# A change to a kernel

A Trainium2 kernel in raw Bass. Each change is traced through the code before it is run; then its result is given, and at the end why.

## The inputs

The reference program's inputs, by name, type and shape:

~~~text
x: float32 [4, 512, 256]
ctx_1024: float32 [4, 64, 256]
L0_attn_q_weight: float32 [256, 16, 16]
L0_attn_v_weight: float32 [256, 16, 16]
L0_attn_out_w: float32 [256, 256]
L0_attn_out_b: float32 [256]
L0_xattn_Wq: float32 [256, 1024]
L0_xattn_bq: float32 [1024]
L0_xattn_Wk: float32 [256, 1024]
L0_xattn_bk: float32 [1024]
L0_xattn_Wv: float32 [256, 1024]
L0_xattn_bv: float32 [1024]
L0_xattn_Wo: float32 [1024, 256]
L0_xattn_bo: float32 [256]
L0_ffn_Ws: float32 [256, 8]
L0_ffn_bs: float32 [8]
L0_ffn_W1: float32 [8, 256, 1024]
L0_ffn_b1: float32 [8, 1024]
L0_ffn_W2: float32 [8, 1024, 256]
L0_ffn_b2: float32 [8, 256]
~~~

## The kernel

This version passes the check below. Parts that the changes do not touch are left out, as marked.

~~~python
def build_program(nc, A, out):
    import concourse.bass as bass
    from concourse import mybir
    from concourse.alu_op_type import AluOpType as ALU
    from contextlib import ExitStack
    import numpy as np
    F32, F32R, BF16 = mybir.dt.float32, mybir.dt.float32r, mybir.dt.bfloat16
    I32, U32 = mybir.dt.int32, mybir.dt.uint32
    ACT = mybir.ActivationFunctionType
    AX = mybir.AxisListType
    P = 128
    T, B, D = A["x"].shape
    ROWS = T * B
    NT = ROWS // P
    NJ = B // P
    MC = D // P
    HS = A["L0_attn_q_weight"].shape[1]
    HD = D // HS
    CB, CK, _ = A["ctx_1024"].shape
    HX = 16
    DK = A["L0_xattn_Wq"].shape[1] // HX
    HK = HX * CK
    NC = HX * DK // P
    E = A["L0_ffn_Ws"].shape[1]
    CAP = ROWS // E
    F = A["L0_ffn_W1"].shape[2]
    FC = F // P
    NH = CAP // P
# ... lines 29 to 34 stand in the diff
    out_rows = out.rearrange("t (j p) d -> p (t j) d", p=P)
    out_flat = out.rearrange("t b d -> (t b) d")
    xn3_dram = nc.dram_tensor("xn3_rows", (ROWS, D), F32, kind="Internal").ap()
    xn3_tiles = xn3_dram.rearrange("(i p) d -> p i d", p=P)
    ctx_rows = A["ctx_1024"].rearrange("b k d -> (b k) d").rearrange("(a p) d -> p a d", p=P)
    chunked = lambda w: w.rearrange("(c p) n -> p c n", p=P)
    wq_s = chunked(A["L0_attn_q_weight"].rearrange("m h d -> m (h d)"))
    wv_s = chunked(A["L0_attn_v_weight"].rearrange("m h d -> m (h d)"))
    ow_s = chunked(A["L0_attn_out_w"])
    class At:
# ... lines 45 to 49 left out
        def within(self, count):
            return not isinstance(self.n, int) or 0 <= self.n < count
# ... lines 52 to 60 left out
    def wait(eng, sem, value):
        if isinstance(value, int) and value <= 0:
            return
        eng.wait_ge(sem, value)
    class Order:
        def __init__(self, eng, sem):
            self.eng, self.sem, self.base, self.k = eng, sem, 0, 0
        def __call__(self, ins):
            self.k += 1
            ins.then_inc(self.sem, 1)
            self.eng.wait_ge(self.sem, self.base + self.k)
        def enter(self, i, links):
            self.before, self.links = self.base + self.k, links
            self.base, self.k = self.before + i * links, 0
        def leave(self, rounds):
            assert self.k == self.links, f"{self.k} links in the loop's body"
            self.base, self.k = self.before + rounds * self.links, 0
    ctx = ExitStack()
    with ctx:
        sem = lambda name: ctx.enter_context(nc.semaphore(name))
        def region(tensors, stack=None):
            got = [(stack or ctx).enter_context(nc.sbuf_tensor(n, s, d)) for n, s, d in tensors]
            return got if len(got) > 1 else got[0]
# ... lines 84 to 93 left out
        ident, mask16 = region([("ident", [P, P], F32), ("mask16", [P, P], F32)])
        blk_ones, blk_tri = region([("blk_ones", [P, P], BF16), ("blk_tri", [P, P], BF16)])
        ones_row = region([("ones_row", [33, P], F32R)])
        neg_half = region([("neg_half", [P, NT], F32)])
        eps_col = region([("eps_col", [P, 1], F32)])
        bias_cols, b1_cols = region([("bias_cols", [P, 3 * NC], F32), ("b1_cols", [P, E * FC], F32)])
        bo_bc, ws_sb, bs_bc = region([("bo_bc", [P, D], F32), ("ws_sb", [P, MC, E], F32), ("bs_bc", [P, E], F32)])
        stats, mv, rstd = region([("stats", [P, NT, 6], F32), ("mv", [P, NT, 2], F32), ("rstd", [P, NT], F32)])
        nmean = region([("nmean", [P, NT], F32)])
# ... lines 103 to 110 stand in the diff
            [("X", [P, NT, D], F32)],
            [("onehot", [P, 2, P, NT], BF16), ("iota_rep", [P, P, NT], BF16), ("xg", [P, 2, NH, D], F32)])
        (bias_row,), (h_hi, h_lo) = overlay(
            [("bias_row", [33, CB, HK], F32R)],
            [("h_hi", [P, FC, CAP], F32R), ("h_lo", [P, FC, CAP], F32R)])
        (G_hi, G_lo), (W1s, W2s) = overlay(
            [("G_hi", [P, CB, MC, HK], F32R), ("G_lo", [P, CB, MC, HK], F32R)],
            [("W1s", [P, 4, MC, F], F32), ("W2s", [P, 4, FC, D], F32)])
        (H_hi, H_lo), attn, (W1_hi, W1_lo, W2_hi, W2_lo) = overlay(
# ... lines 120 to 129 left out
            [("W1_hi", [P, 2, MC, F], F32R), ("W1_lo", [P, 2, MC, F], F32R),
             ("W2_hi", [P, 2, FC, D], F32R), ("W2_lo", [P, 2, FC, D], F32R)])
        (xn1, xnT, q, dif0, sq, acc, wqa, wva, owa, owT, Nw, MTs, dist, ex, den, rden, Wk, ctx_sb,
         bias_raw, b1_raw, ones_raw, bq_wide, outb_bc, Wq) = attn
        dif = [dif0[:], Wq[:].rearrange("p a n -> p (a n)")[:, 0:NP * D].rearrange("p (a n) -> p a n", a=NP)]
        (WqT, mixT, gap, ctxT, Wv, Wo), late, ffn = overlay(
            [("WqT", [P, NC, D], F32), ("mixT", [P, MC, T, P], F32), ("gap", [P, 2 * D], F32),
             ("ctxT", [P, MC, CB * CK], F32), ("Wv", [P, MC, HK], F32),
             ("Wo", [P, NC, D], F32)],
            [("prob", [P, 2, HX, CK], F32), ("xn2", [P, 2, D], F32), ("xT_hi", [P, 2, MC, P], F32R),
# ... lines 140 to 153 stand in the diff
        ld = {n: sem(f"ld_{n}") for n in ("cols", "ctx", "wqa", "attw", "outb", "small", "wq", "wk", "wv")}
        xn3_stored = sem("xn3_stored")
        x2_stored = sem("x2_stored")
        ident_ready, consts_ready, ones_ready = sem("ident_ready"), sem("consts_ready"), sem("ones_ready")
        pool_order, dve_order, act_order = sem("pool_order"), sem("dve_order"), sem("act_order")
        full = [sem(f"full{b}") for b in range(8)]
        cols_ready, ctxT_ready, owT_ready, MT_ready, Nw_ready = (
            sem(n) for n in ("cols_ready", "ctxT_ready", "owT_ready", "MT_ready", "Nw_ready"))
        WqT_ready, bq_wide_ready, kv_zero, kv_ready = (
            sem(n) for n in ("WqT_ready", "bq_wide_ready", "kv_zero", "kv_ready"))
        G_hi_ready, G_ready, brow_hi_ready, brow_ready = (
            sem(n) for n in ("G_hi_ready", "G_ready", "brow_hi_ready", "brow_ready"))
        H_hi_ready, H_ready = sem("H_hi_ready"), sem("H_ready")
        var1_ready, rstd1_ready, xn1_ready, xnT_ready, q_ready = (
            sem(n) for n in ("var1_ready", "rstd1_ready", "xn1_ready", "xnT_ready", "q_ready"))
        dif_ready, sq_ready, dist_ready, ex_ready, weighted, summed, scaled, mixed, mixT_ready = (
            sem(n) for n in ("dif_ready", "sq_ready", "dist_ready", "ex_ready", "weighted", "summed", "scaled",
                             "mixed", "mixT_ready"))
        xb_ready, x1_ready, var2_ready, rstd2_ready = (
            sem(n) for n in ("xb_ready", "x1_ready", "var2_ready", "rstd2_ready"))
# ... lines 174 to 206 left out
        def bank_free(what):
# ... lines 208 to 210 left out
            return banks[b]
        def bank_full(eng, what):
            b, n, _ = where[what]
            eng.wait_ge(full[b], n + 1)
            return banks[b]
# ... lines 216 to 219 left out
        raw = lambda ap: ap.bitcast(F32)
        def bias_load(eng, k, name):
            eng.dma_start(bias_raw[k * NC:(k + 1) * NC, :], A[name].rearrange("(c p) -> c p", p=P)).then_inc(ld["cols"], 16)
        def row_broadcast(ap, n):
            return ap.rearrange("(a n) -> a n", a=1).to_broadcast([P, n])
        def sp_part1(sp):
            def load_x(j):
                sp.dma_start(X[:, j::NJ, :], x_rows[:, j::NJ, :]).then_inc(ld_x[j], 16)
            load_x(0)
            sp.dma_start(wqa[:], wq_s).then_inc(ld["wqa"], 16)
            load_x(1)
            sp.dma_start(ctx_sb[:], ctx_rows).then_inc(ld["ctx"], 16)
            sp.dma_start(owa[:], ow_s).then_inc(ld["attw"], 16)
            sp.dma_start(wva[:], wv_s).then_inc(ld["attw"], 16)
            sp.dma_start(Wq[:], chunked(A["L0_xattn_Wq"])).then_inc(ld["wq"], 16)
            sp.dma_start(Wk[:], chunked(A["L0_xattn_Wk"])).then_inc(ld["wk"], 16)
            load_x(2)
            load_x(3)
            sp.dma_start(Wv[:], chunked(A["L0_xattn_Wv"])).then_inc(ld["wv"], 16)
            sp.dma_start(Wo[:], chunked(A["L0_xattn_Wo"])).then_inc(xn3_stored, 16)
        def pool_constants(pool, order):
# ... lines 241 to 244 left out
            g.affine_select(out=ident[:], in_=ident[:], compare_op=ALU.not_equal, fill=1.0, base=0,
                            pattern=[[-1, P]], channel_multiplier=1).then_inc(ident_ready, 1)
        def pool_tables(pool, order):
# ... lines 248 to 250 left out
            order(g.affine_select(out=m16, in_=m16, compare_op=ALU.is_ge, fill=0.0, base=0,
                                  pattern=[[-HD, P // HD], [0, HD]], channel_multiplier=1))
            order(g.affine_select(out=m16, in_=m16, compare_op=ALU.is_ge, fill=0.0, base=HD - 1,
                                  pattern=[[HD, P // HD], [0, HD]], channel_multiplier=-1))
            order(g.memset(blk_ones[:], 1.0))
            b16 = blk_ones[:].rearrange("p (a n) -> p a n", n=NT)
            order(g.affine_select(out=b16, in_=b16, compare_op=ALU.is_ge, fill=0.0, base=0,
                                  pattern=[[-NT, E], [0, NT]], channel_multiplier=1))
            order(g.affine_select(out=b16, in_=b16, compare_op=ALU.is_ge, fill=0.0, base=NT - 1,
                                  pattern=[[NT, E], [0, NT]], channel_multiplier=-1))
            order(g.affine_select(out=blk_tri[:], in_=blk_ones[:], compare_op=ALU.is_gt, fill=0.0, base=0,
                                  pattern=[[1, P]], channel_multiplier=-1))
# ... lines 263 to 270 stand in the diff
            def inverse_std(tiles, var_ready, n, done):
                pool.wait_ge(var_ready, n)
                order(g.tensor_scalar(rstd[:, tiles], mv[:, tiles, 1], EPS, None, ALU.add))
                k = len(range(*tiles.indices(NT)))
                order(g.tensor_tensor(rstd[:, tiles], rstd[:, tiles], neg_half[:, 0:k], ALU.pow))
                order(g.tensor_tensor(nmean[:, tiles], mv[:, tiles, 0], rstd[:, tiles], ALU.mult))
                g.tensor_scalar(nmean[:, tiles], nmean[:, tiles], -1.0, None, ALU.mult).then_inc(done, 1)
# ... lines 278 to 281 left out
            for s in range(NJ):
                if s >= 1:
                    pool.wait_ge(scaled, s)
                    g.tensor_tensor(acc[:], acc[:], q[:, (s - 1) % 2], ALU.add).then_inc(mixed, 1)
# ... lines 286 to 288 left out
                g.tensor_tensor(X[:, s::NJ, :], X[:, s::NJ, :],
                                outb_bc[:].unsqueeze(1).to_broadcast([P, T, D]), ALU.add).then_inc(xb_ready, 1)
# ... lines 291 to 296 left out
        def pair_sums(eng, w, order):
            order(eng.tensor_tensor(acc[:, 0:2, :], w[:, 0:2, :], w[:, 3:5, :], ALU.add))
            order(eng.tensor_tensor(acc[:, 2:4, :], w[:, 1:3, :], w[:, 3:5, :], ALU.add))
            order(eng.tensor_tensor(acc[:, 1:3, :], acc[:, 1:3, :], w[:, 0:3:2, :], ALU.subtract))
            return eng.tensor_tensor(acc[:, 0:4:3, :], acc[:, 0:4:3, :], w[:, 5:6, :].to_broadcast([P, 2, D]), ALU.add)
        def act_part1(act, order):
# ... lines 303 to 311 left out
            def xnT_evac(j):
                for m in range(MC):
                    ps = bank_full(act, f"T{j}{m}")
                    a.activation(xnT[:, m], v3(ps[:], T), ACT.Copy).then_inc(xnT_ready, 1)
            def q_evac(j, *halves):
                if j >= 2:
                    act.wait_ge(mixed, j - 1)
                for m in halves or range(2):
                    ps = bank_full(act, f"q{j}{m}")
                    a.activation(q[:, j % 2, 2 * m:2 * m + 2], v3(ps[:], 2), ACT.Copy).then_inc(q_ready, 1)
            def WqT_evac(k):
                ps = bank_full(act, f"WqT{k}")
                a.activation(WqT[:, 2 * k:2 * k + 2], v3(ps[:], 2), ACT.Copy).then_inc(WqT_ready, 1)
# ... lines 325 to 334 left out
            def G_evac(c):
                for m in range(MC):
                    ps = bank_full(act, f"G{c}{m}")
                    a.activation(G_hi[:, :, m, c * P:(c + 1) * P], v3(ps[:], CB), ACT.Copy,
                                 scale=DK ** -0.5).then_inc(G_hi_ready, 1)
                ps = bank_full(act, f"brow{c}")
                a.activation(bias_row[:, :, c * P:(c + 1) * P], v3(ps[0:33, :], CB), ACT.Copy,
# ... lines 342 to 345 left out
            act.dma_start(b1_raw[:], A["L0_ffn_b1"].rearrange("e (c p) -> (e c) p", p=P)).then_inc(ld["cols"], 16)
            act.dma_start(outb_bc[:], row_broadcast(A["L0_attn_out_b"], D)).then_inc(ld["outb"], 16)
            act.dma_start(bo_bc[:], row_broadcast(A["L0_xattn_bo"], D)).then_inc(ld["small"], 16)
            act.dma_start(bs_bc[:], row_broadcast(A["L0_ffn_bs"], E)).then_inc(ld["small"], 16)
            act.dma_start(ws_sb[:], chunked(A["L0_ffn_Ws"])).then_inc(ld["small"], 16)
# ... lines 351 to 353 left out
            a.activation(ctxT[:], v3(ps[:], MC), ACT.Copy).then_inc(ctxT_ready, 1)
# ... lines 355 to 357 left out
            a.activation(owT[:], v3(ps[:], MC), ACT.Copy).then_inc(owT_ready, 1)
            ps = bank_full(act, "cols")
            a.activation(bias_cols[:], ps[:, 0:3 * NC], ACT.Copy).then_inc(cols_ready, 1)
            a.activation(b1_cols[:], ps[:, 32:32 + E * FC], ACT.Copy).then_inc(cols_ready, 1)
            WqT_evac(0)
            ps = bank_full(act, "N")
            a.activation(Nw[:], v3(ps[:], MC), ACT.Copy).then_inc(Nw_ready, 1)
            for k in range(1, NC // 2):
                WqT_evac(k)
            for s in range(NJ + 1):
# ... lines 368 to 387 left out
                if s >= 1:
                    for m in range(MC):
                        ps = bank_full(act, f"M{s - 1}{m}")
                        a.activation(mixT[:, m], v3(ps[:], T), ACT.Copy).then_inc(mixT_ready, 1)
# ... lines 392 to 395 left out
        def dve_part1(dve, order):
            v = nc.vector
            def statistics(j, var_ready):
                for t in range(T):
                    ins = v.bn_stats(stats[:, t * NJ + j, :], X[:, t * NJ + j, :])
                order(ins)
                for t in range(T):
                    ins = v.bn_aggr(mv[:, t * NJ + j, :], stats[:, t * NJ + j, :])
                ins.then_inc(var_ready, 1)
            def low_parts(c):
                for m in range(MC):
# ... lines 407 to 409 left out
                    v.scalar_tensor_tensor(out=G_lo[:, :, m, s], in0=v3(ps[:], CB), scalar=DK ** -0.5,
                                           in1=raw(G_hi[:, :, m, s]), op0=ALU.mult, op1=ALU.subtract).then_inc(G_ready, 1)
# ... lines 412 to 414 left out
                v.scalar_tensor_tensor(out=row, in0=v3(ps[32:33, :], CB), scalar=DK ** -0.5,
                                       in1=raw(row), op0=ALU.mult, op1=ALU.subtract).then_inc(brow_ready, 1)
            def add_residual(j):
                dve.wait_ge(xb_ready, j + 1)
                for m in range(2):
                    ps = bank_full(dve, f"y{j}{m}")
                    rows = X[:, 2 * m * NJ + j:(2 * m + 1) * NJ + j + 1:NJ, :]
                    v.tensor_tensor(rows, v3(ps[:], 2), rows, ALU.add).then_inc(x1_ready, 1)
                dve.wait_ge(x1_ready, 2 * (j + 1))
                statistics(j, var2_ready)
            def scale(j):
                dve.wait_ge(summed, j + 1)
                v.tensor_tensor(by_head(acc[:]), by_head(acc[:]),
                                rden[:].rearrange("p a h -> p (a h)").unsqueeze(2).to_broadcast([P, T * HS, HD]),
                                ALU.mult).then_inc(scaled, 1)
            by_head = lambda ap: ap.rearrange("p a (h d) -> p (a h) d", d=HD)
            for j in range(2):
                dve.wait_ge(ld_x[j], 16)
# ... lines 433 to 439 stand in the diff
            dve.wait_ge(cols_ready, 1)
            v.tensor_copy(bq_wide[:], bias_cols[:, 0:NC].unsqueeze(2).to_broadcast([P, NC, 33])).then_inc(bq_wide_ready, 1)
            for s in range(NJ + 1):
                if s < NJ:
                    Q, w = q[:, s % 2], dif[s % 2]
                    dve.wait_ge(q_ready, 2 * (s + 1))
                    if s == 1:
                        dve.wait_ge(WqT_ready, NC // 2)
                    v.tensor_tensor(w[:, 0:3], Q[:, 1:4], Q[:, 0:3], ALU.subtract)
                    v.tensor_tensor(w[:, 3:5], Q[:, 2:4], Q[:, 0:2], ALU.subtract)
                    v.tensor_tensor(w[:, 5:6], Q[:, 3:4], Q[:, 0:1], ALU.subtract).then_inc(dif_ready, 1)
# ... lines 451 to 455 left out
                if s == NJ:
                    dve.wait_ge(scaled, NJ)
                    v.tensor_tensor(acc[:], acc[:], q[:, (NJ - 1) % 2], ALU.add).then_inc(mixed, 1)
                if s < NJ:
# ... lines 460 to 462 left out
                    v.tensor_reduce(dist[:].rearrange("p a h -> p (a h)"),
                                    sq[:].rearrange("p a (h d) -> p (a h) d", d=HD), AX.X, ALU.add).then_inc(dist_ready, 1)
# ... lines 465 to 468 left out
                    v.tensor_tensor(den[:, 0:2], ex[:, 0:2], ex[:, 3:5], ALU.add)
                    order(v.tensor_tensor(den[:, 2:4], ex[:, 1:3], ex[:, 3:5], ALU.add))
                    order(v.tensor_tensor(den[:, 1:3], den[:, 1:3], ex[:, 0:3:2], ALU.add))
                    order(v.tensor_tensor(den[:, 0:4:3], den[:, 0:4:3], ex[:, 5:6].to_broadcast([P, 2, HS]), ALU.add))
                    order(v.tensor_scalar(den[:], den[:], 1.0, None, ALU.add))
                    order(v.reciprocal(rden[:], den[:]))
                    order(v.tensor_scalar(rden[:, 2:4], rden[:, 2:4], -1.0, None, ALU.mult))
                    v.tensor_tensor(by_head(w), by_head(w),
                                    ex[:].rearrange("p a h -> p (a h)").unsqueeze(2).to_broadcast([P, NP * HS, HD]),
                                    ALU.mult).then_inc(weighted, 1)
# ... lines 479 to 594 left out
        LEAD_T, LEAD, LAG = 3, 2, 1
# ... lines 596 to 598 left out
        def run_steps(eng, step, order=None, links=0, before_0=None):
# ... lines 600 to 614 left out
        def pe_H(pe):
            t = nc.tensor
            pe.wait_ge(ld["wv"], 16)
            pe.wait_ge(xn3_stored, 16)
# ... lines 619 to 630 left out
        def act_H(act):
            a = nc.scalar
            for c in range(NC):
# ... lines 634 to 640 left out
                for m in range(2):
                    ps = bank_full(act, f"H{c}{m}")
                    a.activation(H_hi[:, 2 * m:2 * m + 2, c], v3(ps[:], 2), ACT.Copy).then_inc(H_hi_ready, 1)
        def dve_H(dve):
            for c in range(NC):
                for m in range(2):
                    ps = bank_full(dve, f"H{c}{m}")
                    dve.wait_ge(H_hi_ready, 2 * c + m + 1)
                    nc.vector.tensor_tensor(H_lo[:, 2 * m:2 * m + 2, c], v3(ps[:], 2), raw(H_hi[:, 2 * m:2 * m + 2, c]),
                                            ALU.subtract).then_inc(H_ready, 1)
        xn2_ready, xT_full, xT_hi_ready, xT_ready = (sem(n) for n in ("xn2_ready", "xT_full", "xT_hi_ready", "xT_ready"))
        scores_full, max_ready, shifted, exp_ready, rsum_ready, prob_ready = (
            sem(n) for n in ("scores_full", "max_ready", "shifted", "exp_ready", "rsum_ready", "prob_ready"))
        PT_full, PT_hi_ready, PT_ready = sem("PT_full"), sem("PT_hi_ready"), sem("PT_ready")
        x1b_ready, out_full, x2_ready, var3_ready, rstd3_ready, xn3_ready = (
            sem(n) for n in ("x1b_ready", "out_full", "x2_ready", "var3_ready", "rstd3_ready", "xn3_ready"))
        xn3T_full, xn3T_ready, logits_full = sem("xn3T_full"), sem("xn3T_ready"), sem("logits_full")
# ... lines 658 to 662 left out
        def pe_step(pe, k):
            t = nc.tensor
            nxt, new, cur, old = k + LEAD_T, k + LEAD, k, k + (-LAG)
# ... lines 666 to 696 left out
            if old.within(NT):
                s, n = old.slot, old.n
                pe.wait_ge(xn3_ready, n + 1)
                if nxt.within(NT):
                    pe.wait_ge(xT_ready, nxt.n + 1)
# ... lines 702 to 704 left out
            if cur.within(NT):
# ... lines 706 to 712 left out
                mm.then_inc(out_full, 1)
            if old.within(NT):
# ... lines 715 to 719 left out
                mm.then_inc(logits_full, 1)
        def act_step(act, k):
            a = nc.scalar
            nxt, new, cur, old = k + LEAD_T, k + LEAD, k, k + (-LAG)
            if nxt.within(NT):
                s, n = nxt.slot, nxt.n
                wait(act, xT_full, n - 1)
                a.activation(xn2[:, s], X[:, n, :], ACT.Identity, bias=nmean[:, bass.ds(n, 1)],
                             scale=rstd[:, bass.ds(n, 1)]).then_inc(xn2_ready, 1)
            if cur.within(NT):
                s, n = cur.slot, cur.n
                for g in range(2):
                    act.wait_ge(PT_full, 2 * n + g + 1)
                    a.activation(PT_hi[:, s, 4 * g:4 * g + 4], v3(banks[4 + g][:], 4), ACT.Copy).then_inc(PT_hi_ready, 1)
            if nxt.within(NT):
# ... lines 735 to 737 left out
                a.activation(xT_hi[:, s], v3(banks[6][:, 0:D], MC), ACT.Copy).then_inc(xT_hi_ready, 1)
            if old.within(NT):
                s, n = old.slot, old.n
                act.wait_ge(xn3T_full, n + 1)
                a.activation(xn3T[:, s], v3(banks[6][:, 0:D], MC), ACT.Copy).then_inc(xn3T_ready, 1)
# ... lines 743 to 746 left out
        def pool_step(pool, k, order):
            g = nc.gpsimd
            nxt, old, normed = k + LEAD_T, k + (-LAG), k + 1
# ... lines 750 to 754 left out
            if normed.within(NT):
                s, n = normed.slot, normed.n
                pool.wait_ge(rsum_ready, n + 1)
                g.tensor_tensor(prob[:, s], prob[:, s], rsum[:, s].unsqueeze(2).to_broadcast([P, HX, CK]),
                                ALU.mult).then_inc(prob_ready, 1)
            if nxt.within(NT):
                n = nxt.n
                pool.wait_ge(xn2_ready, n + 1)
                g.tensor_tensor(X[:, n, :], X[:, n, :], bo_bc[:], ALU.add).then_inc(x1b_ready, 1)
        def dve_step(dve, k, order):
            v = nc.vector
            nxt, new, cur, old, normed = k + LEAD_T, k + LEAD, k, k + (-LAG), k + 1
            if old.within(NT):
                s, n = old.slot, old.n
                dve.wait_ge(out_full, n + 1)
                dve.wait_ge(x1b_ready, n + 1)
                v.tensor_tensor(X[:, n, :], banks[7][:, 0:D], X[:, n, :], ALU.add).then_inc(x2_ready, 1)
# ... lines 772 to 775 left out
            if old.within(NT):
                last = v.bn_stats(stats3[:, s], X[:, n, :])
            if old.within(NT) or normed.within(NT):
                order(last)
            if normed.within(NT):
                v.reciprocal(rsum[:, normed.slot], sums[:, normed.slot]).then_inc(rsum_ready, 1)
            if old.within(NT):
                v.bn_aggr(mv3[:, s], stats3[:, s]).then_inc(var3_ready, 1)
            if cur.within(NT):
                s, n = cur.slot, cur.n
                for g in range(2):
                    dve.wait_ge(PT_hi_ready, 2 * n + g + 1)
                    c = slice(4 * g, 4 * g + 4)
                    v.tensor_tensor(PT_lo[:, s, c], v3(banks[4 + g][:], 4), raw(PT_hi[:, s, c]),
                                    ALU.subtract).then_inc(PT_ready, 1)
            if old.within(NT):
                s, n = old.slot, old.n
                dve.wait_ge(rstd3_ready, n + 1)
                dve.wait_ge(xn3_stored, 16 * n + 16)
                v.tensor_scalar(xn3[:, s], X[:, n, :], mv3[:, s, 0:1], rstd3[:, s:s + 1],
                                ALU.subtract, ALU.mult).then_inc(xn3_ready, 1)
            if nxt.within(NT):
                s, n = nxt.slot, nxt.n
                dve.wait_ge(xT_hi_ready, n + 1)
                v.tensor_tensor(xT_lo[:, s], v3(banks[6][:, 0:D], MC), raw(xT_hi[:, s]), ALU.subtract).then_inc(xT_ready, 1)
            if new.within(NT):
# ... lines 802 to 808 left out
                for g in range(2):
# ... lines 810 to 812 left out
                    ins = v.tensor_tensor(prob[:, s, hs], ps, mx[:, s, hs].unsqueeze(2).to_broadcast([P, 8, CK]),
                                          ALU.subtract)
                ins.then_inc(shifted, 1)
        def sp_part2(sp):
            for n in range(NT):
                sp.wait_ge(xn3_ready, n + 1)
                sp.wait_ge(xn3_stored, 16 * n + 16)
                sp.dma_start(xn3_tiles[:, n, :], xn3[:, n % 2]).then_inc(xn3_stored, 16)
                if n % NJ == NJ - 1:
                    sp.wait_ge(x2_ready, n + 1)
                    sp.dma_start(out_rows[:, n - NJ + 1:n + 1, :], X[:, n - NJ + 1:n + 1, :]).then_inc(x2_stored, 16)
        def pe_part2(pe):
# ... lines 825 to 827 left out
            pe.wait_ge(ones_ready, 1)
# ... lines 829 to 839 left out
        def pool_part2(pool, order):
            pool.wait_ge(ld["small"], 48)
            run_steps(pool, lambda k: pool_step(pool, k, order), order, NJ)
        logits_ready, shifted3, exp3_ready, probs_ready, keysT_full, count_full, count_ready, trial_ready = (
            sem(n) for n in ("logits_ready", "shifted3", "exp3_ready", "probs_ready", "keysT_full", "count_full",
                             "count_ready", "trial_ready"))
# ... lines 846 to 852 stand in the diff
            order(v.tensor_tensor(logits[:], v3(banks[6][:, D:D + NT * E], NT),
                                  bs_bc[:].unsqueeze(1).to_broadcast([P, NT, E]), ALU.add))
            order(v.tensor_reduce(rowmax[:], logits[:], AX.X, ALU.max))
            v.tensor_tensor(logits[:], logits[:], rowmax[:].unsqueeze(2).to_broadcast([P, NT, E]),
                            ALU.subtract).then_inc(shifted3, 1)
            dve.wait_ge(exp3_ready, 1)
            order(v.tensor_reduce(rowmax[:], logits[:], AX.X, ALU.add))
# ... lines 860 to 879 stand in the diff
            order(v.tensor_scalar(eq[:], keys[:], t_f, None, ALU.is_equal))
            v.tensor_tensor_scan(rank_gt[:], ones_f[:], gt[:], 0.0, ALU.mult, ALU.add)
            order(v.tensor_tensor_scan(rank_eq[:], ones_f[:], eq[:], 0.0, ALU.mult, ALU.add))
            v.tensor_copy(cnt[:, 0:1], rank_gt[:, P - 1:P])
            v.tensor_copy(cnt[:, 1:2], rank_eq[:, P - 1:P]).then_inc(ranks_ready, 1)
            dve.wait_ge(offsets_full, 1)
            order(v.tensor_copy(offs[:, 0:3], banks[1][:, 8:11]))
            order(v.tensor_tensor(offs[:, 1:2], offs[:, 1:2], offs[:, 2:3], ALU.add))
            v.scalar_tensor_tensor(out=rank_gt[:], in0=rank_gt[:], scalar=offs[:, 0:1], in1=gt[:], op0=ALU.add, op1=ALU.mult)
            order(v.scalar_tensor_tensor(out=rank_eq[:], in0=rank_eq[:], scalar=offs[:, 1:2], in1=eq[:],
                                         op0=ALU.add, op1=ALU.mult))
            v.tensor_tensor(keys[:], rank_gt[:], rank_eq[:], ALU.add).then_inc(pos_ready, 1)
            dve.wait_ge(posT_full, 1)
            posT = v3(banks[0][:, 0:P], E)
            order(v.tensor_scalar(second[:], posT, P + 0.5, None, ALU.is_ge))
            order(v.scalar_tensor_tensor(out=posm[:], in0=second[:], scalar=-float(P), in1=posT, op0=ALU.mult, op1=ALU.add))
            dve.wait_ge(vals_split, 1)
            both = second[:].unsqueeze(3).to_broadcast([P, E, NT, NV])
            order(v.tensor_tensor(vals_h[:, :, :, 1], vals[:], both, ALU.mult))
            v.tensor_tensor(vals_h[:, :, :, 0], vals[:], vals_h[:, :, :, 1], ALU.subtract).then_inc(vals_ready, 1)
# ... lines 900 to 905 stand in the diff
            pool.wait_ge(out_full, NT)
            g.iota(iota_rep[:], pattern=[[1, P], [0, NT]], base=1, channel_multiplier=0,
                   allow_small_or_imprecise_dtypes=True).then_inc(iota_ready, 1)
            g.iota(vals[:, :, :, 0], pattern=[[0, E], [1, NT]], base=0, channel_multiplier=0,
                   allow_small_or_imprecise_dtypes=True)
            order(g.iota(vals[:, :, :, 1], pattern=[[0, E], [0, NT]], base=0, channel_multiplier=1,
                         allow_small_or_imprecise_dtypes=True))
            pool.wait_ge(probs_ready, 1)
            order(g.tensor_copy(vals[:, :, :, 2], probs[:]))
            order(g.tensor_tensor(rest[:], probs[:], vals[:, :, :, 2], ALU.subtract))
# ... lines 916 to 928 stand in the diff
            pe.wait_ge(pos_ready, 1)
            t.transpose(banks[0][:, 0:P], keys[:], ident[:]).then_inc(posT_full, 1)
        onehot_ready, list_full, idx_ready, gates_ready = (
# ... lines 932 to 940 stand in the diff
        added = sem("added")
# ... lines 942 to 957 stand in the diff
            for k in EXPERTS:
                nxt2, nxt, cur = k + 2, k + 1, k
# ... lines 960 to 966 stand in the diff
                            wait(pe, h_ready, (FC // 2) * (e - 1) + f // 2 + 1)
                        o = bank[:, (f % 2) * CAP:(f % 2 + 1) * CAP]
                        fs = slice(f * P, (f + 1) * P)
                        for m in range(MC):
                            mm = product3(o, W1_hi[:, s, m, fs], W1_lo[:, s, m, fs], xgT_hi[:, s, m], xgT_lo[:, s, m],
                                          m == 0, m == MC - 1)
                        if f % 2:
                            mm.then_inc(up_full, 1)
                if nxt.within(E):
                    e, s = nxt.n, nxt.slot
                    pe.wait_ge(gathered[s], 32 * (e // 2 + 1))
                    wait(pe, xgT_ready, e)
                    for m in range(MC):
                        for h in range(NH):
                            mm = t.transpose(banks[4][:, m * CAP + h * P:m * CAP + (h + 1) * P],
                                             xg[:, s, h, m * P:(m + 1) * P], ident[:])
                    mm.then_inc(xgT_full, 1)
                if nxt2.within(E):
                    e, s = nxt2.n, nxt2.slot
                    pe.wait_ge(onehot_ready, e + 1)
                    wait(pe, gates_ready, e)
                    for i in range(NT):
                        mm = t.matmul(banks[5][:, 0:NH * NV], onehot[:, s, :, i], vals_h[:, e, i].rearrange("p h v -> p (h v)"),
                                      start=i == 0, stop=i == NT - 1)
# ... lines 991 to 997 stand in the diff
                            if h == 0 and f % 2 == 0:
                                pe.wait_ge(h_ready, (FC // 2) * e + f // 2 + 1)
                            hs = slice(h * P, (h + 1) * P)
                            mm = product3(banks[6 + h][:, 0:D], h_hi[:, f, hs], h_lo[:, f, hs], W2_hi[:, s, f], W2_lo[:, s, f],
                                          f == 0, f == FC - 1)
                        mm.then_inc(down_full, 1)
        def act_part4(act):
            a = nc.scalar
            for k in EXPERTS:
                nxt, cur = k + 1, k
                if cur.within(E):
                    e = cur.n
                    for g in range(FC // 2):
# ... lines 1011 to 1013 left out
                        for f in (2 * g, 2 * g + 1):
                            ins = a.activation(hbuf[:, g % 2, f % 2], banks[g][:, (f % 2) * CAP:(f % 2 + 1) * CAP],
                                               ACT.Gelu_apprx_tanh, bias=b1_cols[:, e * FC + f:e * FC + f + 1])
                        ins.then_inc(gelu_ready, 1)
                if nxt.within(E):
                    e, s = nxt.n, nxt.slot
# ... lines 1020 to 1025 stand in the diff
                    a.activation(W2_hi[:, s], W2s[:, e % 4], ACT.Copy).then_inc(W2_hi_ready, 1)
        def pool_part4(pool, order):
            g = nc.gpsimd
            for k in EXPERTS:
                nxt2, nxt, cur = k + 2, k + 1, k
                if nxt2.within(E):
                    e, s = nxt2.n, nxt2.slot
                    pool.wait_ge(idx_ready, e + 1)
                    if e == 0:
                        pool.wait_ge(xn3_stored, 16 * NT + 16)
                    wait(pool, xgT_full, e - 1)
                    for h in range(NH):
                        g.indirect_dma_start(xg[:, s, h], None, xn3_dram,
                                             bass.IndirectOffsetOnAxis(ap=idx[:, e, h:h + 1], axis=0),
                                             bounds_check=ROWS - 1, oob_is_err=False).then_inc(gathered[s], 16)
                if cur.within(E):
# ... lines 1042 to 1044 left out
                    for h in range(NH):
# ... lines 1046 to 1048 left out
                        g.indirect_dma_start(out_flat, bass.IndirectOffsetOnAxis(ap=idx[:, e, h:h + 1], axis=0),
                                             ybuf[:, h], None, bounds_check=ROWS - 1, oob_is_err=True,
                                             compute_op=ALU.add).then_inc(added, 16)
            pool.wait_ge(added, 16 * NH * E)
        def dve_part4(dve, order):
            v = nc.vector
            dve.wait_ge(iota_ready, 1)
            def outputs(e):
                for h in range(NH):
                    dve.wait_ge(down_full, NH * e + h + 1)
                    dve.wait_ge(b2_loaded, 16 * (e + 1))
                    wait(dve, added, 16 * NH * e)
                    v.tensor_tensor(ybuf[:, h], banks[6 + h][:, 0:D], b2_bc[:, e % 2], ALU.add).then_inc(y_ready, 1)
                    dve.wait_ge(y_ready, NH * e + h + 1)
                    v.tensor_scalar(ybuf[:, h], ybuf[:, h], gates[:, e, h:h + 1], None, ALU.mult).then_inc(yg_ready, 1)
            for k in EXPERTS:
                nxt2, nxt, cur = k + 2, k + 1, k
                if nxt2.within(E):
                    e, s = nxt2.n, nxt2.slot
                    wait(dve, list_full, e - 1)
                    v.tensor_tensor(onehot[:, s], posm[:, e].unsqueeze(1).to_broadcast([P, P, NT]), iota_rep[:],
                                    ALU.is_equal).then_inc(onehot_ready, 1)
                if cur.within(E):
                    e = cur.n
                    for g_ in range(FC // 2):
# ... lines 1074 to 1076 left out
                            wait(dve, down_full, NH * e)
                        fs = slice(2 * g_, 2 * g_ + 2)
                        v.tensor_copy(h_hi[:, fs], hbuf[:, g_ % 2]).then_inc(h_hi_ready, 1)
                        dve.wait_ge(h_hi_ready, n + 1)
                        v.tensor_tensor(h_lo[:, fs], hbuf[:, g_ % 2], raw(h_hi[:, fs]), ALU.subtract).then_inc(h_ready, 1)
                if nxt.within(E):
# ... lines 1083 to 1090 stand in the diff
                    order(v.tensor_copy(list_sb[:, s], v3(banks[5][:, 0:NH * NV], NH)))
# ... lines 1092 to 1098 stand in the diff
                if cur.within(E):
                    outputs(cur.n)
        @block.sync
        def _(sp):
            sp_part1(sp)
            sp_part2(sp)
            sp_part4(sp)
# ... lines 1106 to 1132 left out
def kernel(**inputs):
# ... lines 1134 to 1138 left out
    arrays, A = {}, {}
    for name, a in inputs.items():
        a = np.ascontiguousarray(a)
        arrays[f"in_{name}"] = a
        A[name] = nc.dram_tensor(f"in_{name}", a.shape, mybir.dt.from_np(a.dtype), kind="ExternalInput").ap()
    out = nc.dram_tensor("out_x", inputs["x"].shape, mybir.dt.float32, kind="ExternalOutput").ap()
    build_program(nc, A, out)
    return run_bass_kernel_spmd(nc, [arrays], core_ids=[0]).results[0]["out_x"]
~~~

## The check

Each version is built for the chip and then run in the instruction-level simulator with its race detector on. The run must end, and the outputs must be finite and agree with the reference within bounds. A version can fail by a data race, a semaphore race, a deadlock, NaN or inf, wrong values, a read of memory that it has not written, or a refusal by the build. The simulator fills memory that was never written with NaN and refuses most reads of bytes that still belong to an earlier tile. The race detector takes semaphore waits and drains, with what follows from them, as order. Queue order serves between TensorE's matmuls and transposes, except in the row-tile case below; on another engine it does not order a compute instruction's write after an earlier compute instruction's read, whatever the distance. It also counts as data races, when nothing orders them, two engines on one PSUM bank and 32-partition quadrant, reads included; two matmuls from different row tiles of one tiling mode into one bank and quadrant; and two Pool instructions in which different Q7 cores both read or both write the same 16 partitions, the cores being counted from each operand's start partition. A wait on an engine's compute instruction covers its earlier compute instructions. Most reads of SBUF or PSUM bytes last written under another tensor's name are refused, padding included.

## Change 1, to the kernel above

~~~diff
--- before.py
+++ after.py
@@ -29,6 +29,8 @@
     PAIRS = [(0, 1), (1, 2), (2, 3), (0, 2), (1, 3), (0, 3)]
     NP = len(PAIRS)
     NBITS = 30
+    SEARCHES = NBITS // 2
+    SEARCH_ROUNDS = 3
     EPS = 1e-5
     NV = 5
     x_rows = A["x"].rearrange("t (j p) d -> p (t j) d", p=P)
@@ -103,8 +105,9 @@
         stats3, mv3, rstd3 = region([("stats3", [P, 2, 6], F32), ("mv3", [P, 2, 2], F32), ("rstd3", [P, 2], F32)])
         mx, sums, rsum = region([("mx", [P, 2, HX], F32), ("sums", [P, 2, HX], F32), ("rsum", [P, 2, HX], F32)])
         gates, idx = region([("gates", [P, E, NH], F32), ("idx", [P, E, NH], U32)])
-        bits_f, bits_i = region([("bits_f", [P, NBITS], F32), ("bits_i", [P, NBITS], I32)])
+        trials_f, trials_i = region([("trials_f", [P, SEARCHES + 1, 3], F32), ("trials_i", [P, SEARCHES + 1, 3], I32)])
         probs = region([("probs", [P, E, NT], F32)])
+        flags_all = region([("flags_all", [P, 3, P], BF16)])
         xn3T = region([("xn3T", [P, 2, MC, P], F32)])
         kv_bd = region([("kv_bd", [P, 2, CB, 2, CK], F32)])
         (X,), (onehot, iota_rep, xg) = overlay(
@@ -140,14 +143,14 @@
              ("xT_lo", [P, 2, MC, P], F32R), ("xn3", [P, 2, D], F32),
              ("PT_hi", [P, 2, NC, P], F32R), ("PT_lo", [P, 2, NC, P], F32R)],
             [("xgT_hi", [P, 2, MC, CAP], F32R), ("xgT_lo", [P, 2, MC, CAP], F32R), ("hbuf", [P, 2, 2, CAP], F32),
-             ("ybuf", [P, 2, D], F32), ("keys", [P, P], F32), ("thr", [P, 1], I32), ("trial", [P, 1], I32),
-             ("step_i", [P, 1], I32), ("cnt", [P, 2], BF16), ("junk", [P, P], BF16), ("gt", [P, P], F32),
+             ("ybuf", [P, 2, D], F32), ("keys", [P, P], F32), ("thr", [P, 1], I32), ("trial", [P, 3], I32), ("base", [P, 3], I32), ("reached", [P, 1], F32), ("flags", [P, 3], F32),
+             ("step_i", [P, 1], I32), ("cnt", [P, 3], BF16), ("gt", [P, P], F32),
              ("eq", [P, P], F32), ("rank_gt", [P, P], F32), ("rank_eq", [P, P], F32), ("ones_f", [P, P], F32),
              ("offs", [P, 4], F32), ("vals", [P, E, NT, NV], BF16), ("vals_h", [P, E, NT, NH, NV], BF16),
              ("posm", [P, E, NT], BF16), ("second", [P, E, NT], F32), ("list_sb", [P, 2, NH, NV], F32),
              ("rest", [P, E, NT], F32), ("b2_bc", [P, 2, D], F32), ("logits", [P, NT, E], F32), ("rowmax", [P, NT], F32)])
         prob, xn2, xT_hi, xT_lo, xn3, PT_hi, PT_lo = late
-        (xgT_hi, xgT_lo, hbuf, ybuf, keys, thr, trial, step_i, cnt, junk, gt, eq, rank_gt, rank_eq, ones_f, offs,
+        (xgT_hi, xgT_lo, hbuf, ybuf, keys, thr, trial, base, reached, flags, step_i, cnt, gt, eq, rank_gt, rank_eq, ones_f, offs,
          vals, vals_h, posm, second, list_sb, rest, b2_bc, logits, rowmax) = ffn
         banks = [ctx.enter_context(nc.psum_tensor(f"bank{i}", [P, 512], F32)) for i in range(8)]
         ld_x = [sem(f"ld_x{j}") for j in range(NJ)]
@@ -263,8 +266,11 @@
             order(g.memset(ones_raw[:], 0.0))
             order(g.memset(ones_raw[0:1, :], 1.0))
             order(g.memset(ones_raw[32:33, :], 1.0))
-            for b in range(NBITS):
-                g.memset(bits_f[:, b:b + 1], float(2 ** (NBITS - 1 - b)))
+            for r in range(SEARCHES):
+                g.memset(trials_f[:, r, 0:1], float(4 ** (SEARCHES - 1 - r)))
+            order(g.memset(trials_f[:, SEARCHES], 0.0))
+            g.tensor_scalar(trials_f[:, 0:SEARCHES, 1], trials_f[:, 0:SEARCHES, 0], 2.0, None, ALU.mult)
+            g.tensor_scalar(trials_f[:, 0:SEARCHES, 2], trials_f[:, 0:SEARCHES, 0], 3.0, None, ALU.mult)
             g.memset(kv_bd[:], 0.0).then_inc(consts_ready, 1)
         def pool_part1(pool, order):
             g = nc.gpsimd
@@ -433,7 +439,7 @@
                 statistics(j, var1_ready)
             dve.wait_ge(consts_ready, 1)
             order(v.tensor_copy(ones_row[:], ones_raw[:]))
-            v.tensor_copy(bits_i[:], bits_f[:]).then_inc(ones_ready, 1)
+            v.tensor_copy(trials_i[:], trials_f[:]).then_inc(ones_ready, 1)
             ps = bank_full(dve, "MT")
             v.tensor_tensor(MTs[:], v3(ps[:, 0:MC * P], MC), mask16[:].unsqueeze(1).to_broadcast([P, MC, P]),
                             ALU.mult).then_inc(MT_ready, 1)
@@ -846,7 +852,17 @@
         ranks_ready, offsets_full, pos_ready, posT_full, vals_split, vals_ready = (
             sem(n) for n in ("ranks_ready", "offsets_full", "pos_ready", "posT_full", "vals_split", "vals_ready"))
         iota_ready, const_vals = sem("iota_ready"), sem("const_vals")
+        PER_ROUND = SEARCHES // SEARCH_ROUNDS
         flat3 = lambda ap: ap.rearrange("p a b -> p (a b)")
+        EARLY = 2
+        W_loaded = [sem(f"W_loaded{k}") for k in range(4)]
+        W1_hi_ready, W2_hi_ready, W1_ready, W2_ready, W_early = (
+            sem(n) for n in ("W1_hi_ready", "W2_hi_ready", "W1_ready", "W2_ready", "W_early"))
+        def wait_weights(eng, which, e):
+            if e < EARLY:
+                eng.wait_ge(W_early, 2 * e + which + 1)
+            else:
+                eng.wait_ge((W1_ready, W2_ready)[which], e - EARLY + 1)
         def dve_part3(dve, order):
             v = nc.vector
             dve.wait_ge(logits_full, NT)
@@ -860,20 +876,29 @@
             order(v.reciprocal(rowmax[:], rowmax[:]))
             v.tensor_tensor(probs[:].rearrange("p e i -> p i e"), logits[:],
                             rowmax[:].unsqueeze(2).to_broadcast([P, NT, E]), ALU.mult).then_inc(probs_ready, 1)
-            order(v.memset(thr[:], 0))
+            v.memset(thr[:], 0)
             v.memset(ones_f[:], 1.0)
+            order(v.tensor_copy(trial[:], trials_i[:, 0]))
             dve.wait_ge(keysT_full, 1)
             order(v.tensor_copy(keys[:], banks[0][:, 0:P]))
-            with dve.Fori(0, NBITS) as i:
-                order.enter(i, 3)
-                order(v.tensor_tensor(trial[:], thr[:], bits_i[:, bass.ds(i, 1)], ALU.bitwise_or))
-                v.tensor_scalar(junk[:], keys[:], trial[:].bitcast(F32), None, ALU.is_ge, ALU.add,
-                                accum_out=cnt[:, 0:1]).then_inc(count_ready, 1)
-                dve.wait_ge(count_full, i + 1)
-                order(v.tensor_scalar(step_i[:], banks[1][:, 0:1], CAP - 0.5, bits_f[:, bass.ds(i, 1)],
-                                      ALU.is_ge, ALU.mult))
-                order(v.tensor_tensor(thr[:], thr[:], step_i[:], ALU.bitwise_or))
-            order.leave(NBITS)
+            with dve.Fori(0, SEARCH_ROUNDS) as i:
+                order.enter(i, 3 * PER_ROUND)
+                for r in range(PER_ROUND):
+                    search = i * PER_ROUND + r
+                    low = lambda k, n=3: trials_f[:].rearrange("p a b -> p (a b)")[:, bass.ds(3 * k, n)]
+                    for b in range(3):
+                        ins = v.tensor_scalar(flags_all[:, b], keys[:], trial[:, b:b + 1].bitcast(F32), None,
+                                              ALU.is_ge, ALU.add, accum_out=cnt[:, b:b + 1])
+                    ins.then_inc(count_ready, 1)
+                    v.tensor_tensor(base[:], thr[:].to_broadcast([P, 3]),
+                                    trials_i[:].rearrange("p a b -> p (a b)")[:, bass.ds(3 * (search + 1), 3)], ALU.bitwise_or)
+                    dve.wait_ge(count_full, search + 1)
+                    order(v.tensor_scalar(flags[:], banks[1][:, 0:3], CAP - 0.5, None, ALU.is_ge, ALU.add,
+                                          accum_out=reached[:]))
+                    order(v.tensor_tensor(step_i[:], reached[:], low(search, 1), ALU.mult))
+                    v.tensor_tensor(trial[:], base[:], step_i[:].to_broadcast([P, 3]), ALU.bitwise_or)
+                    order(v.tensor_tensor(thr[:], thr[:], step_i[:], ALU.bitwise_or))
+            order.leave(SEARCH_ROUNDS)
             t_f = thr[:].bitcast(F32)
             dve.wait_ge(xn3_stored, 16 * NT + 16)
             v.tensor_scalar(gt[:], keys[:], t_f, None, ALU.is_gt)
@@ -900,6 +925,11 @@
         def act_part3(act):
             act.wait_ge(shifted3, 1)
             nc.scalar.activation(logits[:], logits[:], ACT.Exp).then_inc(exp3_ready, 1)
+            act.wait_ge(out_full, NT)
+            for e in range(EARLY):
+                act.wait_ge(W_loaded[e], 32)
+                nc.scalar.activation(W1_hi[:, e], W1s[:, e], ACT.Copy).then_inc(W1_hi_ready, 1)
+                nc.scalar.activation(W2_hi[:, e], W2s[:, e], ACT.Copy).then_inc(W2_hi_ready, 1)
         def pool_part3(pool, order):
             g = nc.gpsimd
             pool.wait_ge(x2_stored, 16 * NT // NJ)
@@ -916,13 +946,19 @@
             order(g.tensor_copy(vals[:, :, :, 3], rest[:]))
             order(g.tensor_tensor(rest[:], rest[:], vals[:, :, :, 3], ALU.subtract))
             g.tensor_copy(vals[:, :, :, 4], rest[:]).then_inc(vals_split, 1)
+            for e in range(EARLY):
+                pool.wait_ge(W1_hi_ready, e + 1)
+                g.tensor_tensor(W1_lo[:, e], W1s[:, e], raw(W1_hi[:, e]), ALU.subtract).then_inc(W_early, 1)
+                pool.wait_ge(W2_hi_ready, e + 1)
+                g.tensor_tensor(W2_lo[:, e], W2s[:, e], raw(W2_hi[:, e]), ALU.subtract).then_inc(W_early, 1)
         def pe_part3(pe):
             t = nc.tensor
             pe.wait_ge(probs_ready, 1)
             t.transpose(banks[0][:, 0:P], flat3(probs[:]), ident[:]).then_inc(keysT_full, 1)
-            with pe.Fori(0, NBITS) as i:
-                pe.wait_ge(count_ready, i + 1)
-                t.matmul(banks[1][:, 0:1], blk_ones[:], cnt[:, 0:1], start=True, stop=True).then_inc(count_full, 1)
+            with pe.Fori(0, SEARCH_ROUNDS) as i:
+                for r in range(PER_ROUND):
+                    pe.wait_ge(count_ready, i * PER_ROUND + r + 1)
+                    t.matmul(banks[1][:, 0:3], blk_ones[:], cnt[:], start=True, stop=True).then_inc(count_full, 1)
             pe.wait_ge(ranks_ready, 1)
             t.matmul(banks[1][:, 8:10], blk_tri[:], cnt[:, 0:2], start=True, stop=True)
             t.matmul(banks[1][:, 10:11], blk_ones[:], cnt[:, 0:1], start=True, stop=True).then_inc(offsets_full, 1)
@@ -932,9 +968,6 @@
             sem(n) for n in ("onehot_ready", "list_full", "idx_ready", "gates_ready"))
         gathered = [sem("gathered0"), sem("gathered1")]
         xgT_full, xgT_hi_ready, xgT_ready = sem("xgT_full"), sem("xgT_hi_ready"), sem("xgT_ready")
-        W_loaded = [sem(f"W_loaded{k}") for k in range(4)]
-        W1_hi_ready, W2_hi_ready, W1_ready, W2_ready = (
-            sem(n) for n in ("W1_hi_ready", "W2_hi_ready", "W1_ready", "W2_ready"))
         up_full, gelu_ready, h_hi_ready, h_ready, down_full, y_ready, yg_ready, b2_loaded = (
             sem(n) for n in ("up_full", "gelu_ready", "h_hi_ready", "h_ready", "down_full", "y_ready", "yg_ready",
                              "b2_loaded"))
@@ -942,16 +975,22 @@
         EXPERTS = [At(0, e, 2) for e in range(-2, E)]
         def sp_part4(sp):
             sp.wait_ge(scores_full, NT)
-            sp.wait_ge(offsets_full, 1)
             for e in range(E):
                 if e >= 4:
-                    sp.wait_ge(W1_ready, e - 3)
-                    sp.wait_ge(W2_ready, e - 3)
+                    wait_weights(sp, 0, e - 4)
+                    wait_weights(sp, 1, e - 4)
+                    sp.wait_ge(gathered[(e - 3) % 2], 32 * ((e - 3) // 2 + 1))
                 sp.dma_start(W1s[:, e % 4], A["L0_ffn_W1"][e].rearrange("(c p) f -> p c f", p=P)).then_inc(W_loaded[e % 4], 16)
                 sp.dma_start(W2s[:, e % 4], A["L0_ffn_W2"][e].rearrange("(c p) d -> p c d", p=P)).then_inc(W_loaded[e % 4], 16)
+                if e == 0:
+                    sp.wait_ge(logits_full, NT)
+                    sp.wait_ge(xn3_stored, 16 * NT + 16)
                 if e >= 2:
-                    sp.wait_ge(y_ready, 2 * (e - 1))
-                    sp.wait_ge(b2_loaded, 16 * e)
+                    continue
+                sp.dma_start(b2_bc[:, e % 2], row_broadcast(A["L0_ffn_b2"][e], D)).then_inc(b2_loaded, 16)
+            for e in range(2, E):
+                sp.wait_ge(y_ready, 2 * (e - 1))
+                sp.wait_ge(b2_loaded, 16 * e)
                 sp.dma_start(b2_bc[:, e % 2], row_broadcast(A["L0_ffn_b2"][e], D)).then_inc(b2_loaded, 16)
         def pe_part4(pe):
             t = nc.tensor
@@ -960,7 +999,7 @@
                 if cur.within(E):
                     e, s = cur.n, cur.slot
                     pe.wait_ge(xgT_ready, e + 1)
-                    pe.wait_ge(W1_ready, e + 1)
+                    wait_weights(pe, 0, e)
                     for f in range(FC):
                         bank = banks[f // 2]
                         if f % 2 == 0:
@@ -991,7 +1030,7 @@
                     mm.then_inc(list_full, 1)
                 if cur.within(E):
                     e, s = cur.n, cur.slot
-                    pe.wait_ge(W2_ready, e + 1)
+                    wait_weights(pe, 1, e)
                     for h in range(NH):
                         wait(pe, y_ready, NH * (e - 1) + h + 1)
                         for f in range(FC):
@@ -1020,6 +1059,8 @@
                     act.wait_ge(xgT_full, e + 1)
                     wait(act, up_full, (FC // 2) * (e - 1))
                     a.activation(xgT_hi[:, s], v3(banks[4][:], MC), ACT.Copy).then_inc(xgT_hi_ready, 1)
+                    if e < EARLY:
+                        continue
                     act.wait_ge(W_loaded[e % 4], 32 * (e // 4 + 1))
                     a.activation(W1_hi[:, s], W1s[:, e % 4], ACT.Copy).then_inc(W1_hi_ready, 1)
                     wait(act, down_full, NH * (e - 1))
@@ -1083,8 +1124,9 @@
                     e, s = nxt.n, nxt.slot
                     dve.wait_ge(xgT_hi_ready, e + 1)
                     v.tensor_tensor(xgT_lo[:, s], v3(banks[4][:], MC), raw(xgT_hi[:, s]), ALU.subtract).then_inc(xgT_ready, 1)
-                    dve.wait_ge(W1_hi_ready, e + 1)
-                    v.tensor_tensor(W1_lo[:, s], W1s[:, e % 4], raw(W1_hi[:, s]), ALU.subtract).then_inc(W1_ready, 1)
+                    if e >= EARLY:
+                        dve.wait_ge(W1_hi_ready, e + 1)
+                        v.tensor_tensor(W1_lo[:, s], W1s[:, e % 4], raw(W1_hi[:, s]), ALU.subtract).then_inc(W1_ready, 1)
                 if nxt2.within(E):
                     e, s = nxt2.n, nxt2.slot
                     dve.wait_ge(list_full, e + 1)
@@ -1092,7 +1134,7 @@
                     v.scalar_tensor_tensor(out=idx[:, e], in0=list_sb[:, s, :, 0], scalar=float(P), in1=list_sb[:, s, :, 1],
                                            op0=ALU.mult, op1=ALU.add).then_inc(idx_ready, 1)
                     v.tensor_reduce(gates[:, e], list_sb[:, s, :, 2:NV], AX.X, ALU.add).then_inc(gates_ready, 1)
-                if nxt.within(E):
+                if nxt.within(E) and nxt.n >= EARLY:
                     e, s = nxt.n, nxt.slot
                     dve.wait_ge(W2_hi_ready, e + 1)
                     v.tensor_tensor(W2_lo[:, s], W2s[:, e % 4], raw(W2_hi[:, s]), ALU.subtract).then_inc(W2_ready, 1)
~~~

### Trace

1. The hunks, in order.
- Constants: `SEARCHES` = 15, `SEARCH_ROUNDS` = 3.
- `bits_f`, `bits_i` become `trials_f`, `trials_i` [P,16,3]; new region `flags_all` [P,3,P].
- `ffn` overlay: `trial` [P,3], new `base`, `reached`, `flags`, `cnt` [P,3]; `junk` removed.
- `pool_tables`: new memsets and two `tensor_scalar` on `trials_f`.
- `dve_part1`: copies `trials_f` to `trials_i`.
- `PER_ROUND` = 5, `EARLY` = 2, semaphore `W_early`, `wait_weights`; W semaphores declared earlier.
- `dve_part3`: radix-4 search; `count_ready`, `count_full`, bank 1 columns 0:3.
- `act_part3`: early `W1_hi`, `W2_hi` copies for experts 0 and 1.
- `pool_part3`: early `W1_lo`, `W2_lo`, incrementing `W_early`.
- `pe_part3`: loop of 3×5, matmul with 3 columns.
- `sp_part4`: drops `offsets_full`, adds `gathered`, `logits_full`, `xn3_stored` waits; b2 loads for e ≥ 2 move to a second loop.
- `pe_part4`, `act_part4`, `dve_part4`: `wait_weights`, and experts 0 and 1 skipped.

2. Sizes. `NT * E` columns are transposed into P rows, so NT·E = 128. `32 * (e // 2 + 1)` gives NH = 2 and CAP = 256. ROWS = 128·NT = 256·E, so NT = 16 and E = 8.

3. `trials_f` on Pool. The memsets write column 0 of rows 0..14 and all of row 15. `order(g.memset(trials_f[:, SEARCHES], 0.0))` waits on the last memset, which covers the earlier ones before the two `tensor_scalar` read column 0. They write columns 1 and 2, disjoint. `consts_ready` on the `kv_bd` memset covers them for the DVE copy. All 48 values per partition are written; the largest, 3·4^14 = 805306368, fits I32. All operands start at partition 0, so each Q7 core keeps its own 16 partitions.

4. Values of the search. Search k tests `thr | {1,2,3}·4^(14-k)`. `reached` counts the trials whose total is at least CAP, 0..3 and monotone. `step_i = reached · trials_f[3k]`. `base = thr | trials_i[k+1]` with the old `thr`, and `trial = base | step_i` equals new `thr | trials[k+1]`. For k = 14 the slice starts at 45 with length 3, row 15, zeros, within 48. The arithmetic matches the binary search. Links: three `order` calls per r, 15 per trip, equal to `3 * PER_ROUND`.

5. DVE ordering in one search. The sequence is: three counts (write `flags_all`, `cnt`; read `trial`), A `base ← thr`, wait `count_full`, B `order(flags, reached)`, C `order(step_i)`, D `trial ← base, step_i` with no order, E `order(thr ← thr | step_i)`.
- A reads `thr`, written by the previous E, which is ordered; at search 0 `v.memset(thr[:], 0)` is covered by `order(v.tensor_copy(trial[:], trials_i[:, 0]))`.
- D reads `base` from A: B's wait covers A.
- D overwrites `trial` read by the counts: B's wait covers them.
- E overwrites `thr` read by A: covered by B.
- Next counts read `trial` from D: E's wait covers D.
- Next A overwrites `base` read by D, next C overwrites `step_i` read by D and E: E's wait again.
- D and E both only read `step_i`.
Each edge has a wait.

6. DVE and PE on `cnt` and bank 1. Search 0: PE waits `count_ready` ≥ 1, matmul, `count_full` = 1, B reads. Search 1's counts overwrite `cnt` after `dve.wait_ge(count_full, 1)`. PE's next write to bank 1 waits `count_ready` ≥ 2, issued after B completed. Search 7 (i=1, r=2) waits 8 on both sides; search 14 waits 15. All three columns of `cnt` are written before the matmul reads `cnt[:]`. After the loop the `cnt` copies follow `count_full` 15.

7. The first copy reads `trials_i`, written on DVE in part 1 and covered by many later `order` waits. It writes `trial` in the `ffn` overlay after `logits_full` ≥ NT, at the same point as the `thr` memset. The overlay shrank by 256 bytes (`junk`) and grew by a few tens of bytes, so later tensors moved relative to the `late` tensors. `xn3` lies in `late` behind `prob` (2·16·CK·4 bytes, with HK = NC·128), `xn2`, `xT_hi` and `xT_lo`; the `overlay` helper is cut and padding is not printed, so the overlap is not formed in bytes here.

8. Is the overlay move a race with the `xn3` store? The wait `dve.wait_ge(xn3_stored, 16 * NT + 16)` stands before `gt` is written, which indicates `gt` onward may overlap `xn3`. `base`, `reached`, `flags` sit before `cnt`, in space up to where `junk` was, and `junk` was written in the loop before that wait; `flags_all` was moved to its own region. With small paddings the new tensors end below the old end of `junk`. `b2_bc` is loaded by SP only after `logits_full` and the final `xn3_stored`; `logits_full` NT follows all PE reads of PT through `out_full` matmuls earlier in queue order.

9. Early ACT copies. `W1_hi`, `W2_hi` alias `H_hi`, `H_lo` and `attn`. `act.wait_ge(out_full, NT)` orders them after the last PE reads of H. `W_loaded[e]` ≥ 32 means both DMAs landed. `W1s` aliases G; SP keeps `scores_full` ≥ NT. Pool writes `W1_lo[:, e]` after `W1_hi_ready` e+1, which carries `out_full`. Pool reads `W1s` after that same chain. Slots e = 0, 1 match `At(0, e, 2)`.

10. Counts. `W1_hi_ready` reaches 2 in part 3, expert 2 makes 3, DVE waits e+1 = 3. `W1_ready` counts from expert 2: e − 1. `W_early` increments come in order W1(0), W2(0), W1(1), W2(1): values 1..4, matching 2e+which+1. SP at e=4 waits `W_early` 1 and 2, at e=7 `W1_ready` 2 (expert 3). ACT's write of `W1_hi` slot 0 for expert 2 follows `up_full` (FC/2)·1, after PE waited `W_early`, so Pool's reads are covered; `W2_hi` likewise through `down_full`.

11. Is `b2_loaded` safe? SP issues b2(0) and b2(1) with no wait between; `outputs(0)` waits `b2_loaded` ≥ 16 with two DMAs on one semaphore. The Trainium skill, "DMA: Bandwidth & Descriptors", warns that a later DMA's increments can fill such a count. The earlier version also issued both without a `b2_loaded` wait, but there they sat between weight loads just the same; the pattern is unchanged by the diff. By then SP has not waited for 32 before e=2, which needs `y_ready` 2. The pattern is inherited rather than new; the passing run accepted it.

12. Deadlock through the moved b2 loop? b2(2) is issued only after SP's e=7 weight load, which waits for `W1_ready`, `W2_ready` ≥ 2 (expert 3) and `gathered[0]` ≥ 96 (expert 4). DVE writes W1_lo(3), W2_lo(3) at k=2 as `nxt`, before `outputs(2)` at the end of that trip. W2_hi(3) on ACT waits `down_full` 2·2 (experts 0, 1): no b2(2). Expert 4's gather on Pool is at k=2, after `idx_ready` 5 (DVE k=2, before `outputs(2)`) and after Pool's k=1 scatter, needing only `outputs(1)`. `xgT_full` 3 comes at PE k=1. `list_full` 5 at PE k=2 needs `up` of expert 2 (`h_ready` of expert 1), `gathered` of 3, `gates_ready` 4. No link needs b2(2). SP then waits `y_ready` 2, loads b2(2), and the cycle stays open. Part 3: Pool waits `x2_stored`, issued in `sp_part2`; SP's `logits_full` wait precedes W(1) and is met.

13. The new `gathered` waits use whole pairs (64, 64, 96, 96 for e = 5, 4+…): e=4 slot 1 ≥ 32, e=5 slot 0 ≥ 64, e=6 slot 1 ≥ 64, e=7 slot 0 ≥ 96. The next pair on a slot waits `xgT_full`, after PE's wait on that value, but not after SP's wait. SP may still be blocked while Pool increments beyond; the value itself was reached by a fixed pair, so the wait is met by the same increments.

14. Weighing. No certain fault appears. Space grows by about 1 KiB, total not formable. Residual risks: the overlay shift, `accum_out` with a PSUM input, and SBUF space. The riskiest new access is ACT's early write of `W1_hi` over H, closed by `act.wait_ge(out_full, NT)`. The forecast is a pass.

Verdict before the run: it passes the check (chance of passing: 62 in 100).

### Result

The version passed the check.

## Why change 1 passed

A near version failed with a data race:

~~~text
RaceCondition: Single-core race (core 0)
WRITE(junk) without proper synchronization with prior op WRITE(junk) which is DVE instruction #392, but this WRITE is only synchronized with DVE instructions through #391.
Prior Instruction I-1916 : DVE TensorScalarPtr out=[dt.bfloat16@junk_set:[[128, 128], [1, 128]], dt.bfloat16@cnt_set:[[3, 128], [1, 1]]] in=[dt.float32@keys_set:[[128, 128], [1, 128]], dt.float32@trial_set:[[3, 128], [1, 1]]] op0=AluOpType.is_ge reverse0=False op1=AluOpType.add reverse1=False apply_transpose=False is_tensor_scalar_addr=False is_scalar_tensor_tensor=False is_tensor_tensor_scan=False negate_second_output=False 
[cut]
~~~

From that version to this one (the hunks that bear on the fault; 2 others are left out):

~~~diff
--- before.py
+++ after.py
@@ -108,4 +108,5 @@
         trials_f, trials_i = region([("trials_f", [P, SEARCHES + 1, 3], F32), ("trials_i", [P, SEARCHES + 1, 3], I32)])
         probs = region([("probs", [P, E, NT], F32)])
+        flags_all = region([("flags_all", [P, 3, P], BF16)])
         xn3T = region([("xn3T", [P, 2, MC, P], F32)])
         kv_bd = region([("kv_bd", [P, 2, CB, 2, CK], F32)])
@@ -887,5 +888,5 @@
                     low = lambda k, n=3: trials_f[:].rearrange("p a b -> p (a b)")[:, bass.ds(3 * k, n)]
                     for b in range(3):
-                        ins = v.tensor_scalar(junk[:], keys[:], trial[:, b:b + 1].bitcast(F32), None,
+                        ins = v.tensor_scalar(flags_all[:, b], keys[:], trial[:, b:b + 1].bitcast(F32), None,
                                               ALU.is_ge, ALU.add, accum_out=cnt[:, b:b + 1])
                     ins.then_inc(count_ready, 1)
~~~

The tightest spot is the three counts issued back to back on VectorE in `for b in range(3)`, with no wait between them; only the third carries `then_inc(count_ready, 1)`. They hold because each writes its own bytes: `flags_all[:, b]` of the new [P, 3, P] region, and `cnt[:, b:b + 1]`. The next search rewrites the same slices only after `dve.wait_ge(count_full, search + 1)` and three `order` waits.

The near version wrote `junk[:]` in all three. The message reports WRITE(junk) against DVE #392 while synchronized only through #391, likely the b = 1 count against the b = 0 count. The rule comes from the message: two writes to the same bytes on VectorE need a wait or an explicit drain between them, and queue order does not serve. The Trainium skill, "VectorE: DVE Perf Modes", measures same-engine read-after-write only and does not say for write-after-write. No printed line reads `junk`, so harm on a chip is not shown (not run).

In the original kernel `junk[:]` was written once per trip, with `count_full` and the `order` waits between trips.

The `b2_loaded` ≥ 16 wait with two loads issued stands in both passing versions. No wait on `b2_loaded` itself closes it, and the simulator pass settles nothing about the chip.

The trace in hindsight. Step 5 decided it, but incompletely: its edge list never tests the three unordered counts against each other, the place where the near version failed; only `flags_all[:, b]` and `cnt[:, b:b + 1]` being disjoint closes that. Step 14 named ACT's `W1_hi` write as riskiest instead.

Step 13's "(64, 64, 96, 96" is false: e = 4..7 wait 32, 64, 64, 96, as its own list then gives.

Steps 7 and 8 rested on a guessed layout and skipped `v.memset(ones_f[:], 1.0)`, issued before the `xn3_stored` wait; steps 8 and 9 rested on left-out PE lines. Step 11 closed on the earlier version doing the same.

The run settles space, the overlay shift and `accum_out` from PSUM for build and simulator.

To carry over. When one VectorE instruction with a throwaway output becomes several issued back to back, check that each writes disjoint bytes, the throwaway output included, or that a wait or an explicit drain stands between them; the race detector counts the write-after-write even if nothing reads the data.
